# A change to a kernel

A Trainium2 kernel in Tile. Each change is traced through the code before it is run; then its result is given, and at the end why.

## The inputs

From the reference program:

~~~python
kernel_name = 'mk_gnn_ffn_d1_gnn_r16_9a5b85'
~~~

The reference program's inputs, by name, type and shape:

~~~text
x: float32 [3125, 256]
src: int32 [103125]
dst: int32 [103125]
L0_gnn_W_in: float32 [256, 256]
L0_gnn_b_in: float32 [256]
L0_gnn_W_out: float32 [256, 256]
L0_gnn_b_out: float32 [256]
L0_ffn_gamma: float32 [256]
L0_ffn_beta: float32 [256]
L0_ffn_Wr: float32 [256, 8]
L0_ffn_br: float32 [8]
L0_ffn_W1: float32 [8, 256, 512]
L0_ffn_b1: float32 [8, 512]
L0_ffn_W2: float32 [8, 512, 256]
L0_ffn_b2: float32 [8, 256]
~~~

## The kernel

This version passes the check below. Parts that the changes do not touch are left out, as marked.

~~~python
from contextlib import ExitStack
import concourse.bass as bass
import concourse.tile as tile
from concourse import mybir
from concourse.ap import dram_disjoint_views
from concourse.bass import ds
from concourse.masks import make_identity
from concourse._compat import with_exitstack
F32 = mybir.dt.float32
F16 = mybir.dt.float16
F32R = mybir.dt.float32r
BF16 = mybir.dt.bfloat16
I32 = mybir.dt.int32
# ... lines 14 to 16 left out
AX = mybir.AxisListType
P = 128
N = 3125
D = 256
NT = 25
LAST = N - (NT - 1) * P
HP = P // 2
ORDER = (*range(NT - 2), NT - 1, NT - 2)
NE = 103125
NCH = (NE + P - 1) // P
G = 12
NCP = NCH + G
CG = (NCH + P - 1) // P
CLAST = NCH - (CG - 1) * P
STEPS = 6
NE_X = 8
H = 512
HT = H // P
EPS = 1e-5
W = 16
HALF = 4
NH = NT * P // (W * HALF)
NG = NT * P // W // 2
CK = 5
CAP = CK * P
ROW = CAP + 8
SPAN = ((0, 8), (2, 12), (5, 16), (8, 16), (12, 16))
NEP = NCP * P
S = 5
SEEN = 20
SLOT = 256
ROUNDS = -(-N // SLOT)
ALL = ROUNDS * NE_X
NS = -(-2 * N // SLOT) + NE_X - 1
SOON = 4
NSLOT = 27 - SOON
READY = ((10 - SOON, 5), (16 - SOON, 10), (21 - SOON, 15), (24 - SOON, 20))
LIST = 27 * P
# ... lines 55 to 62 stand in the diff
def bcast(src, n):
    return bass.AP(tensor=src.tensor, offset=src.offset, ap=[[0, P], [1, n]])
def general_diffusion(tc, x, src_pm, dst_pm, dst_cm, w_in, b_in_pm, w_out, b_out_sb, eps_sb, ident, acc):
    nc = tc.nc
    gctx = ExitStack()
    work = gctx.enter_context(tc.tile_pool(name="g_work", bufs=2))
    const = gctx.enter_context(tc.tile_pool(name="g_const", bufs=1))
    dram = gctx.enter_context(tc.tile_pool(name="g_dram", bufs=1, space=bass.MemoryType.DRAM))
    t0 = const.tile([P, NT, D + 1], F32, name="g_t0")
    t1 = const.tile([P, NT, D], F32, name="g_t1")
    inv_deg = const.tile([P, NT], F32, name="g_inv_deg")
    w_in_sb = const.tile([P, 2, D], F32, name="g_w_in")
    nc.sync.dma_start(w_in_sb, w_in.rearrange("(k p) o -> p k o", p=P))
    w_out_sb = const.tile([P, 2, D], F32, name="g_w_out")
    nc.sync.dma_start(w_out_sb, w_out.rearrange("(k p) o -> p k o", p=P))
    adj = dram.tile([NT, P, NT * P], F32, name="g_adj")
    nc.vector.memset(t0[:, :, D:D + 1], 1.0)
    nc.vector.memset(acc[:, NT - 1, :], 0.0)
    for t in range(NT):
        rows = LAST if t == NT - 1 else P
        nc.sync.dma_start(acc[:rows, t, :], x[t * P:t * P + rows, :])
    with tc.tile_pool(name="g_ps_in", bufs=2, space=bass.MemoryType.PSUM) as ps:
        for t in range(NT):
            st = work.tile([P, 6], F32, name="st")
            nc.vector.bn_stats(st, acc[:, t, :])
            m2 = work.tile([P, 2], F32, name="m2")
            nc.vector.bn_aggr(m2, st)
            rs = work.tile([P, 1], F32, name="rs")
            nc.scalar.activation(rs, m2[:, 1:2], AF.Sqrt, bias=eps_sb, scale=1.0)
            nc.vector.reciprocal(rs, rs)
            xn = work.tile([P, D], F32, name="xn")
            nc.vector.tensor_scalar(xn, acc[:, t, :], m2[:, 0:1], rs,
                                    op0=ALU.subtract, op1=ALU.mult)
            pt = ps.tile([P, 2, P], F32, name="pt")
            for k in range(2):
                nc.tensor.transpose(pt[:, k, :], xn[:, k * P:(k + 1) * P], ident)
# ... lines 99 to 114 left out
    with tc.tile_pool(name="g_blocks", bufs=2) as blocks:
        with ExitStack() as build:
            keys = build.enter_context(tc.tile_pool(name="g_keys", bufs=1))
            lim = keys.tile([1, 2 * NT], I32, name="lim")
            with tc.tile_pool(name="g_range", bufs=1) as rng, \
                    tc.tile_pool(name="g_ps_r", bufs=1, space=bass.MemoryType.PSUM) as ps:
                dc = rng.tile([P, CG, P], I32, name="dc")
# ... lines 122 to 128 left out
                for g0, g1, n in ((0, CG - 1, P), (CG - 1, CG, CLAST)):
                    nc.vector.tensor_reduce(lo[:n, g0:g1], dc[:n, g0:g1, :], axis=AX.X, op=ALU.min)
                    nc.vector.tensor_reduce(hi[:n, g0:g1], dc[:n, g0:g1, :], axis=AX.X, op=ALU.max)
                first = rng.tile([P, NT], F32, name="first")
                nc.gpsimd.iota(first, pattern=[[P, NT]], base=0, channel_multiplier=0,
                               allow_small_or_imprecise_dtypes=True)
                after = rng.tile([P, NT], F32, name="after")
                nc.gpsimd.iota(after, pattern=[[P, NT]], base=P, channel_multiplier=0,
                               allow_small_or_imprecise_dtypes=True)
                up = rng.tile([P, CG], F32, name="up")
                nc.gpsimd.iota(up, pattern=[[P, CG]], base=1, channel_multiplier=1,
                               allow_small_or_imprecise_dtypes=True)
                down = rng.tile([P, CG], F32, name="down")
                nc.gpsimd.iota(down, pattern=[[-P, CG]], base=NCH, channel_multiplier=-1,
# ... lines 143 to 145 left out
                for g in range(CG):
                    m = work.tile([P, NT], F32, name="m")
                    nc.vector.tensor_scalar(m, after, lo[:, g:g + 1], None, op0=ALU.is_gt)
# ... lines 149 to 157 left out
                nc.vector.tensor_reduce(top, pe1, axis=AX.X, op=ALU.max)
# ... lines 159 to 166 left out
            with tc.tile_pool(name="g_ints", bufs=1) as ints:
                si = ints.tile([P, NCP], I32, name="si")
                nc.scalar.dma_start(si, src_pm)
                di = ints.tile([P, NCP], I32, name="di")
                nc.scalar.dma_start(di, dst_pm)
                a = ints.tile([P, NCP], I32, name="a")
                b = ints.tile([P, NCP], I32, name="b")
# ... lines 174 to 182 left out
            nc.gpsimd.iota(places, pattern=[[1, NT * P]], base=-(NT * P // 2),
                           channel_multiplier=0, allow_small_or_imprecise_dtypes=True)
            lanes = keys.tile([P, P], F16, name="lanes")
            nc.gpsimd.iota(lanes, pattern=[[1, P]], base=0, channel_multiplier=0,
# ... lines 187 to 189 left out
            hot = build.enter_context(tc.tile_pool(name="g_hot", bufs=2))
            ps_a = build.enter_context(tc.tile_pool(name="g_ps_a", bufs=1, space=bass.MemoryType.PSUM))
            spans = [(s, min(s + 512, NT * P)) for s in range(0, NT * P, 512)]
            for j in range(NT):
# ... lines 194 to 199 left out
                with tc.For_i(c0, c1, G) as c:
                    key = hot.tile([P, G], F32, name="key")
                    nc.vector.tensor_scalar(key, dhi[:, ds(c, G)], float(j), FAR,
                                            op0=ALU.not_equal, op1=ALU.mult)
                    nc.vector.tensor_add(key, key, kk[:, ds(c, G)])
                    lane = hot.tile([P, G], F32, name="lane")
                    nc.vector.tensor_copy(lane, slo[:, ds(c, G)])
# ... lines 207 to 216 left out
                blk = blocks.tile([P, NT * P], F32, name="blk")
                for n, (s, t) in enumerate(spans):
                    if n % 2:
                        nc.scalar.copy(blk[:, s:t], pa[:, s:t])
                    else:
                        nc.vector.tensor_copy(blk[:, s:t], pa[:, s:t])
                nc.sync.dma_start(adj[j, :, :], blk)
                pd = ps_a.tile([P, D + 1], F32, name="pd")
                for i in range(NT):
                    nc.tensor.matmul(pd, blk[:, i * P:(i + 1) * P], t0[:, i, :],
# ... lines 227 to 232 left out
        with tc.tile_pool(name="g_ps_d", bufs=3, space=bass.MemoryType.PSUM) as ps:
            for step in range(2, STEPS + 1):
                old, new = (t1, t0) if step % 2 == 0 else (t0, t1)
                with tc.For_i(0, NT, 1) as j:
                    blk = blocks.tile([P, NT * P], F32, name="blk")
                    nc.sync.dma_start(blk, adj[ds(j, 1), :, :].rearrange("a p n -> p (a n)"))
                    pd = ps.tile([P, D], F32, name="pd")
                    for i in range(NT):
                        nc.tensor.matmul(pd, blk[:, i * P:(i + 1) * P], old[:, i, :D],
                                         start=(i == 0), stop=(i == NT - 1))
                    deg = work.tile([P, 1], F32, name="deg")
                    nc.vector.tensor_copy(deg, inv_deg[:, ds(j, 1)])
                    term = work.tile([P, D], F32, name="term")
                    nc.vector.tensor_scalar(term, pd, deg, 1.0 / step, op0=ALU.mult, op1=ALU.mult)
                    if step < STEPS:
                        nc.vector.tensor_copy(new[:, ds(j, 1), :D].rearrange("p a d -> p (a d)"), term)
                    there = acc[:, ds(j, 1), :].rearrange("p a d -> p (a d)")
# ... lines 250 to 272 left out
):
    nc = tc.nc
    const = ctx.enter_context(tc.tile_pool(name="const", bufs=1))
    work = ctx.enter_context(tc.tile_pool(name="work", bufs=2))
    dram = ctx.enter_context(tc.tile_pool(name="dram", bufs=1, space=bass.MemoryType.DRAM))
# ... lines 278 to 280 left out
    keys = build.enter_context(tc.tile_pool(name="keys", bufs=1))
    before = ExitStack()
    prep = before.enter_context(tc.tile_pool(name="prep", bufs=1))
    ps = before.enter_context(tc.tile_pool(name="ps_k", bufs=2, space=bass.MemoryType.PSUM))
    diffuse, evens = ExitStack(), ExitStack()
    t1 = diffuse.enter_context(tc.tile_pool(name="odd", bufs=1, side="right")).tile(
        [P, NT, 2 * D], F32R, name="t1")
    t0 = evens.enter_context(tc.tile_pool(name="even", bufs=1, side="right")).tile(
        [P, NT, 2 * D], F32R, name="t0")
    intro = ExitStack()
    given = intro.enter_context(tc.tile_pool(name="given", bufs=1, side="right"))
    acc = const.tile([P, NT, D], F32, name="acc")
    nc.vector.memset(acc[:, NT - 1, :], 0.0)
    first_i = prep.tile([NG, NCH], I32, name="first_i")
    di = prep.tile([P, NCP], I32, name="di")
# ... lines 296 to 298 left out
    si = prep.tile([P, NCP], I32, name="si")
# ... lines 300 to 319 left out
    big = const.tile([1, 1], I32, name="big")
# ... lines 321 to 336 left out
    nc.gpsimd.iota(steps, pattern=[[1, count], [0, 2]], base=0, channel_multiplier=0,
# ... lines 338 to 340 left out
    for k, (a, b) in enumerate(SPAN):
# ... lines 342 to 347 left out
    for n, v in enumerate(cuts):
        nc.vector.memset(below_t[:, n:n + 1], 0.5 - v)
    sign_of = keys.tile([P, len(tests)], F32, name="sign_of")
    for n, (_, _, v) in enumerate(tests):
        nc.vector.memset(sign_of[:, n:n + 1], v)
    low = keys.tile([NG, 2], F32, name="low")
    nc.gpsimd.iota(low, pattern=[[NG * W, 2]], base=0, channel_multiplier=W,
# ... lines 355 to 358 left out
    nc.gpsimd.iota(digits, pattern=[[8, 2], [1, 8]], base=0, channel_multiplier=0,
                   allow_small_or_imprecise_dtypes=True)
    of_i = keys.tile([NG, 2, 2], I32, name="of_i")
    nc.gpsimd.iota(of_i[:, 0, :], pattern=[[NG, 2]], base=0, channel_multiplier=1)
# ... lines 363 to 367 left out
    nc.gpsimd.iota(upto, pattern=[[1, NT]], base=0, channel_multiplier=0,
                   allow_small_or_imprecise_dtypes=True)
    eighth = keys.tile([NG, 2, 8], F16, name="eighth")
    nc.vector.tensor_tensor(eighth, upto[:, None, :8].to_broadcast([NG, 2, 8]),
                            of[:, 0, :, None].to_broadcast([NG, 2, 8]), op=ALU.is_equal)
# ... lines 373 to 376 left out
    nc.vector.tensor_tensor(twice, upto[:, None, :8].to_broadcast([NG, 2, 8]),
                            again[:, 0, :, None].to_broadcast([NG, 2, 8]), op=ALU.is_equal)
    nc.vector.tensor_tensor(twice, twice, again[:, 1, :, None].to_broadcast([NG, 2, 8]), op=ALU.mult)
    nc.vector.tensor_add(eighth, eighth, twice)
    in_tile = keys.tile([NG, 2, NT], F16, name="in_tile")
    nc.vector.tensor_tensor(in_tile, upto[:, None, :].to_broadcast([NG, 2, NT]),
                            of[:, 1, :, None].to_broadcast([NG, 2, NT]), op=ALU.is_equal)
# ... lines 384 to 388 left out
    lane_i = prep.tile([P, NCP], I32, name="lane_i")
# ... lines 390 to 394 left out
    none = prep.tile([P, ends], F16, name="none")
    nc.vector.tensor_scalar(none, si[:, NCP - ends:], 0.0, 2048.0, op0=ALU.is_lt, op1=ALU.mult)
    nc.vector.tensor_add(part[:, 2, NCP - ends:], part[:, 2, NCP - ends:], none)
# ... lines 398 to 420 left out
    row_i = prep.tile([NG, 2, P], I32, name="row_i")
    for g in range(2):
        nc.gpsimd.indirect_dma_start(
            row_i[:, g, :], None, dst_cm,
            bass.IndirectOffsetOnAxis(ap=chunk_i[:, g:g + 1], axis=0))
# ... lines 426 to 430 left out
    nc.vector.scalar_tensor_tensor(start_i, chunk, float(P), within, op0=ALU.mult, op1=ALU.add)
# ... lines 432 to 435 left out
    for g in range(2):
        nc.gpsimd.indirect_dma_start(
            rec[:, g, :, :].rearrange("p n v -> p (n v)"), None, edges,
            bass.IndirectOffsetOnAxis(ap=start_i[:, g:g + 1], axis=0))
# ... lines 440 to 469 left out
    nc.vector.tensor_tensor(deg_at, deg_h[:, :, None, :].to_broadcast([NG, 2, 8, W]),
                            eighth[:, :, :, None].to_broadcast([NG, 2, 8, W]), op=ALU.mult)
# ... lines 472 to 500 left out
    hot = build.enter_context(tc.tile_pool(name="hot", bufs=2, reuse_waits="tile"))
    build.enter_context(tc.tile_pool(name="gap", bufs=1)).tile([P, 128], mybir.dt.uint8, name="gap")
    blocks = build.enter_context(tc.tile_pool(name="blocks", bufs=2, reuse_waits="tile"))
    ps_a = build.enter_context(tc.tile_pool(name="ps_a", bufs=2, space=bass.MemoryType.PSUM,
                                            reuse_waits="tile"))
    proj = intro.enter_context(tc.tile_pool(name="proj", bufs=1, side="right"))
    ps_o = intro.enter_context(tc.tile_pool(name="ps_o", bufs=1, space=bass.MemoryType.PSUM, side="right"))
    ps_t = intro.enter_context(tc.tile_pool(name="ps_t", bufs=2, space=bass.MemoryType.PSUM, side="right"))
# ... lines 509 to 557 left out
    ps_1 = build.enter_context(tc.tile_pool(name="ps_1", bufs=2, space=bass.MemoryType.PSUM,
                                            reuse_waits="tile"))
    ps_b = build.enter_context(tc.tile_pool(name="ps_b", bufs=1, space=bass.MemoryType.PSUM,
# ... lines 561 to 568 left out
    def checked():
        nc.vector.tensor_mul(found, found, sign_of)
        nc.vector.tensor_reduce(bad[:, 2:3], found, axis=AX.X, op=ALU.add)
# ... lines 572 to 574 left out
        nc.vector.tensor_reduce(bad1, bad, axis=AX.X, op=ALU.add)
# ... lines 576 to 578 left out
        nc.vector.tensor_reduce(bad2, pb[:1, :P], axis=AX.X, op=ALU.add)
        nc.vector.tensor_scalar(big, bad2, 0.5, None, op0=ALU.is_gt)
    def build_tile(j):
        blk = blocks.tile([P, NT * P], F32R, name="blk")
        by_dst = blk.rearrange("p (i q) -> p q i", q=P)
        for h in (2 * j, 2 * j + 1):
            if h * HALF * W >= N:
                half = blk.rearrange("p (i q) -> p i q", q=P)
                nc.vector.tensor_copy(half[:, :, HP:], half[:, :, :HP].bitcast(F32))
# ... lines 588 to 590 left out
            nc.vector.tensor_tensor(
                left.rearrange("p k a l u -> p (k a) l u"),
                steps[:, None, :P, :].to_broadcast([P, nl, P, 2]),
                lane[:, h, :, :].rearrange("p k (a u) -> p (k a) u", u=2)[:, :, None, :]
                .to_broadcast([P, nl, P, 2]), op=ALU.is_equal)
            right = []
            for k, (a, b) in enumerate(SPAN):
                m = (b - a) * NT
                r = hot.tile([P, HALF // 2, m, 2], BF16, name=f"right{k}")
                nc.vector.tensor_tensor(
                    r, steps[:, None, :m, :].to_broadcast([P, HALF // 2, m, 2]),
                    place[:, h, k, :].rearrange("p (a u) -> p a u", u=2)[:, :, None, :]
                    .to_broadcast([P, HALF // 2, m, 2]), op=ALU.is_equal)
                right.append(r)
            for a in range(HALF // 2):
                n = 2 * h + a
                pa = (ps_b if j > 1 and n % 3 == 2 else ps_a).tile([P, 2, 512], F32, name="pa")
                for u in range(2):
                    for k, (lo, hi) in enumerate(SPAN):
                        nc.tensor.matmul(pa[:, u, lo * NT:hi * NT], left[:, k, a, :, u],
                                         right[k][:, a, :, u], start=(k == 0), stop=(k == CK - 1),
                                         skip_group_check=True)
                q = ((h % 2) * HALF + 2 * a) * W
                nc.scalar.copy(
                    by_dst[:, q:q + 2 * W, :].rearrange("p (u q) i -> p u q i", u=2),
                    pa[:, :, :W * NT].rearrange("p u (q i) -> p u q i", i=NT))
        full = (NT - 1) * P
        nc.sync.dma_start(blk[HP:, full:].bitcast(F32), blk[:HP, full:].bitcast(F32))
        stored.append(nc.sync.dma_start(adj[j], blk.bitcast(F32)))
        return blk
    def finish(j, pd, step, new):
        inv = inv_deg[:, step - 1, j:j + 1]
        low = work.tile([P, D], F32, name="low")
        lows.append(nc.scalar.activation(low, pd[:, D:], AF.Copy, scale=inv))
        term = work.tile([P, D], F32, name="term")
        put = nc.vector.scalar_tensor_tensor(term, pd[:, :D], inv, low, op0=ALU.mult, op1=ALU.add)
        if new is not None and j < NT - 1:
            split(new[:, j, :], term)
        elif new is not None:
            stack(new, term, step == 1)
        if step > 1:
            put = nc.vector.tensor_add(acc[:, j, :], acc[:, j, :], term)
        return put
    lows = []
    def add_late(j, t, bias):
        term = early.tile([P, D], F32, name="early")
        part = t[:, j, :].bitcast(F32)
        nc.vector.tensor_add(term, part[:, :D], part[:, D:])
        if bias:
            nc.vector.tensor_add(term, term, b_out_sb)
# ... lines 641 to 662 stand in the diff
    blk = build_tile(0)
    for j in range(NT):
        if 2 <= j < 12:
            n = 2 * YK // 10
# ... lines 667 to 675 stand in the diff
            n = D if i == NT - 1 else 2 * D
            nc.tensor.matmul(pd[:, :n], blk[:, i * P:(i + 1) * P], t0[:, i, :n],
                             start=(i == 0), stop=(i == NT - 2), skip_group_check=True)
        last = finish(j, pd, 1, t1)
        if 8 <= j < 8 + len(tests):
            check_spans(j - 8)
        elif j == 8 + len(tests):
            checked()
        blk = ahead
    build.close()
    best = const.tile([P, NT, 8], F32, name="best")
    who = const.tile([P, NT, 8], U32, name="who")
    g0 = const.tile([P, NT], F32, name="g0")
    g1 = const.tile([P, NT], F32, name="g1")
    sched = const.tile([1, 2, NS], I32, name="sched")
    rare = const.tile([1, 1], I32, name="rare")
    used = const.tile([1, NE_X], I32, name="used")
    roots, placed = [], []
    def make_router(kept, stack, soon):
        const2 = kept.enter_context(tc.tile_pool(name="const2", bufs=1, side="right"))
        gp = kept.enter_context(tc.tile_pool(name="table", bufs=1, side="right"))
        rows_pool = stack.enter_context(tc.tile_pool(name="rows", bufs=2, side="right"))
        ps = stack.enter_context(tc.tile_pool(name="ps_o", bufs=1, space=bass.MemoryType.PSUM))
        ps_r = ps
        work2 = stack.enter_context(tc.tile_pool(name="work2", bufs=2))
        state = {}
        gamma_sb = const2.tile([P, D], F32, name="gamma_sb")
        nc.scalar.dma_start(gamma_sb, bcast(gamma, D))
        beta_sb = const2.tile([P, D], F32, name="beta_sb")
        nc.scalar.dma_start(beta_sb, bcast(beta, D))
        wr_sb = const2.tile([P, 2, NE_X], F32, name="wr_sb")
        nc.scalar.dma_start(wr_sb, wr.rearrange("(k p) e -> p k e", p=P))
        br_sb = const2.tile([P, NE_X], F32, name="br_sb")
        nc.scalar.dma_start(br_sb, bcast(br, NE_X))
        eps_eps = const2.tile([P, 1], F32, name="eps_eps")
        nc.vector.memset(eps_eps, EPS * EPS)
        lane_f = const2.tile([P, 1], F32, name="lane_f")
        nc.gpsimd.iota(lane_f, pattern=[[0, 1]], base=0, channel_multiplier=1,
                       allow_small_or_imprecise_dtypes=True)
        row_f = const2.tile([P, P], F32, name="row_f")
        nc.gpsimd.iota(row_f, pattern=[[1, P]], base=0, channel_multiplier=0,
                       allow_small_or_imprecise_dtypes=True)
        before = const2.tile([P, P], BF16, name="before")
        nc.vector.tensor_scalar(before, row_f, lane_f, None, op0=ALU.is_gt)
        after = const2.tile([P, P], F32, name="after")
        nc.vector.tensor_scalar(after, row_f, lane_f, None, op0=ALU.is_lt)
        ones_b = const2.tile([P, P], BF16, name="ones_b")
        nc.vector.memset(ones_b, 1.0)
        ids = const2.tile([P, NE_X], F32, name="ids")
        nc.gpsimd.iota(ids, pattern=[[1, NE_X]], base=0, channel_multiplier=0,
                       allow_small_or_imprecise_dtypes=True)
        lists = const2.tile([P, NE_X], F32, name="lists")
        nc.gpsimd.iota(lists, pattern=[[LIST, NE_X]], base=0, channel_multiplier=0,
                       allow_small_or_imprecise_dtypes=True)
        node = const2.tile([P, NT, 2], I32, name="node")
        nc.gpsimd.iota(node, pattern=[[1, NT], [YK, 2]], base=0, channel_multiplier=NT)
# ... lines 732 to 734 left out
        nc.gpsimd.iota(aside, pattern=[[P, 2]], base=NULL + 2 * SLOT, channel_multiplier=1,
# ... lines 736 to 738 left out
        one_i = gp.tile([ALL, 2], I32, name="one_i")
        nc.gpsimd.iota(one_i, pattern=[[0, 2]], base=0, channel_multiplier=1)
        nc.vector.tensor_scalar(one_i[:, 0:1], one_i[:, 0:1], 3, None, op0=ALU.arith_shift_right)
        nc.vector.tensor_scalar(one_i[:, 1:2], one_i[:, 1:2], NE_X - 1, None, op0=ALU.bitwise_and)
        from_row = gp.tile([ALL, 1], F32, name="from_row")
        nc.vector.tensor_scalar(from_row, one_i[:, 0:1], float(SLOT), None, op0=ALU.mult)
        piece = gp.tile([ALL, 3], F32, name="piece")
        nc.vector.memset(piece, 1.0)
        nc.vector.tensor_copy(piece[:, 1:2], one_i[:, 1:2])
        nc.vector.tensor_scalar(piece[:, 0:1], piece[:, 1:2], float(LIST), None, op0=ALU.mult)
        nc.vector.tensor_add(piece[:, 0:1], piece[:, 0:1], from_row)
        spare = gp.tile([1, NS], F32, name="spare")
        nc.vector.memset(spare, -float(NULL))
        nc.vector.memset(spare[:, NSLOT - 1:NSLOT], -float(NULL + SLOT))
        ours = gp.tile([ALL, NE_X], F32, name="ours")
        nc.vector.tensor_scalar(ours, ids[:ALL], piece[:, 1:2], None, op0=ALU.is_equal)
        row_of = gp.tile([ALL, ROUNDS, NE_X], F32, name="row_of")
        nc.gpsimd.iota(row_of, pattern=[[SLOT, ROUNDS], [0, NE_X]], base=0, channel_multiplier=0,
                       allow_small_or_imprecise_dtypes=True)
        turn = gp.tile([ALL, NS], F32, name="turn")
        nc.gpsimd.iota(turn, pattern=[[1, NS]], base=0, channel_multiplier=0,
                       allow_small_or_imprecise_dtypes=True)
        counts = const2.tile([P, NT // S + 1, NE_X], BF16, name="counts")
        nc.vector.memset(counts[:, 0, :], 0.0)
        done = const2.tile([ALL, SOON], F32, name="done")
# ... lines 764 to 766 left out
        def route(t):
            s = t % S
            if s == 0:
                state["xg"] = rows_pool.tile([P, S, 2, DX], F32, name="xg")
                nc.gpsimd.tensor_copy(
                    state["xg"][:, :, :, D:].bitcast(I32).rearrange("p s k a -> p s (k a)"), node[:, t:t + S, :])
            xg = state["xg"]
# ... lines 774 to 790 left out
            pl = ps_r.tile([P, NE_X], F32, name="pl")
            for k in range(2):
                nc.tensor.matmul(pl, xt[:, k, :], wr_sb[:, k, :], start=(k == 0), stop=(k == 1))
            lg = work2.tile([P, NE_X], F32, name="lg")
            nc.vector.tensor_add(lg, pl, br_sb)
            nc.vector.max(best[:, t, :], lg)
            nc.vector.max_index(who[:, t, :], best[:, t, :], lg)
            if s < S - 1:
                return
            g = t - s
            whof = work2.tile([P, S, 2], F32, name="whof")
            nc.vector.tensor_copy(whof, who[:, g:g + S, :2])
            eq = work2.tile([P, S, 2, NE_X], F32, name="eq")
            nc.vector.tensor_tensor(eq, ids[:, None, None, :].to_broadcast([P, S, 2, NE_X]),
                                    whof[:, :, :, None].to_broadcast([P, S, 2, NE_X]),
# ... lines 806 to 808 left out
            both = work2.tile([P, S, NE_X], BF16, name="both")
            nc.vector.tensor_add(both, eq[:, :, 0, :], eq[:, :, 1, :])
            so_far = counts[:, g // S, :]
            pp = ps_r.tile([P, S, NE_X], F32, name="pl")
            nc.tensor.matmul(pp, before, both, start=True, stop=False, skip_group_check=True)
            nc.tensor.matmul(pp, ones_b, so_far[:, None, :].to_broadcast([P, S, NE_X]),
                             start=False, stop=False, skip_group_check=True)
            for q in range(S - 1):
                nc.tensor.matmul(pp[:, q + 1:, :], ones_b,
                                 both[:, q:q + 1, :].to_broadcast([P, S - 1 - q, NE_X]),
                                 start=False, stop=(q == S - 2), skip_group_check=True)
            here = work2.tile([P, NE_X], F32, name="here")
            nc.vector.tensor_reduce(here, both.rearrange("p s e -> p e s"), axis=AX.X, op=ALU.add)
            nc.vector.tensor_add(routed, routed, here)
            nc.vector.tensor_copy(counts[:, g // S + 1, :], routed)
            if soon and t == SEEN - 1:
                ps1 = ps_r.tile([ALL, SOON], F32, name="pl")
                nc.tensor.matmul(ps1, ones_b[:, :ALL], counts[:, g // S + 1, :SOON], start=True, stop=True)
                nc.vector.tensor_scalar(done, ps1, float(SLOT), 2.0, op0=ALU.is_ge, op1=ALU.mult)
            at_row = work2.tile([P, S, NE_X], F32, name="at_row")
            nc.vector.tensor_tensor(at_row, pp, lists[:, None, :].to_broadcast([P, S, NE_X]),
                                    op=ALU.add)
            nc.vector.tensor_tensor(eq, eq, at_row[:, :, None, :].to_broadcast([P, S, 2, NE_X]),
                                    op=ALU.mult)
            to_f = work2.tile([P, S, 2], F32, name="to_f")
            nc.vector.tensor_reduce(to_f, eq, axis=AX.X, op=ALU.add)
            if t == NT - 1:
                nc.vector.tensor_add(to_f[:, s, :], to_f[:, s, :], aside)
            to = work2.tile([P, S, 2], U32, name="to")
            nc.vector.tensor_copy(to, to_f)
            for q in range(S):
                for k in range(2):
                    placed.append(nc.gpsimd.indirect_dma_start(
                        xs_at[2 * (g + q) + k],
                        bass.IndirectOffsetOnAxis(ap=to[:, q, k:k + 1], axis=0),
                        xg[:, q, k, :], None))
        def lists_end():
# ... lines 846 to 853 stand in the diff
            nc.vector.reciprocal(per, per)
            nc.vector.tensor_tensor(ahead, row_of, per[:, None, :].to_broadcast([ALL, ROUNDS, NE_X]),
                                    op=ALU.mult)
            nc.vector.tensor_add(ahead[:, 0, :SOON], ahead[:, 0, :SOON], done)
            ahead = ahead.rearrange("p k e -> p (k e)")
            junk = gp.tile([ALL, ALL], F32, name="junk")
            mine = gp.tile([ALL, 1], F32, name="mine")
            nc.vector.scalar_tensor_tensor(junk, ahead, 1.0, ident[:ALL, :ALL], op0=ALU.mult, op1=ALU.mult,
                                           accum_out=mine)
            less = gp.tile([ALL, 2], F32, name="less")
            nc.vector.tensor_scalar(junk, ahead, mine, None, op0=ALU.is_lt, op1=ALU.add,
                                    accum_out=less[:, 0:1])
            nc.vector.scalar_tensor_tensor(junk, ahead, mine, after[:ALL, :ALL], op0=ALU.is_equal,
                                           op1=ALU.mult, accum_out=less[:, 1:2])
            none = gp.tile([ALL, 1], F32, name="none")
            nc.vector.tensor_scalar(none, mine, 1.0, 1000.0, op0=ALU.is_ge, op1=ALU.mult)
            rank = gp.tile([ALL, 1], F32, name="rank")
            nc.vector.scalar_tensor_tensor(rank, less[:, 0:1], less[:, 1:2], none, op0=ALU.add,
                                           op1=ALU.add)
            hit = gp.tile([ALL, NS], F32, name="hit")
            nc.vector.tensor_scalar(hit, turn, rank, None, op0=ALU.is_equal)
            pq = ps_r.tile([1, 3, NS], F32, name="pl")
            for n in range(3):
                nc.tensor.matmul(pq[:, n, :], piece[:, n:n + 1], hit, start=True, stop=True)
            nothing = gp.tile([1, NS], F32, name="nothing")
# ... lines 879 to 899 stand in the diff
                "p (n e) -> p n e", e=NE_X)
            nc.tensor.matmul(pg, ones_b[:, :ALL], counts[:, 1:1 + len(READY), :], start=True, stop=True)
            sooner = gp.tile([ALL, len(READY), NE_X], F32, name="sooner")
            nc.vector.tensor_tensor(sooner, pg, ours[:, None, :].to_broadcast([ALL, len(READY), NE_X]),
                                    op=ALU.mult)
            upto = gp.tile([ALL, len(READY)], F32, name="upto")
            nc.vector.tensor_reduce(upto, sooner, axis=AX.X, op=ALU.add)
            late = gp.tile([ALL, len(READY) + 1], BF16, name="late")
            there = gp.tile([ALL, 1], F32, name="there")
            nc.vector.tensor_scalar(there, mine, 1.0, None, op0=ALU.is_lt)
            for n, (i, _) in enumerate((*READY, (NSLOT, NT))):
                if n < len(READY):
                    nc.vector.tensor_scalar(upto[:, n:n + 1], upto[:, n:n + 1], from_row, there,
                                            op0=ALU.is_gt, op1=ALU.mult)
                nc.vector.scalar_tensor_tensor(
                    late[:, n:n + 1], rank, float(i), upto[:, n:n + 1] if n < len(READY) else there,
                    op0=ALU.is_ge, op1=ALU.mult)
            po = ps_x.tile([P, 2, SLOT], F32, name="px")[:1, 0, :len(READY) + 1]
            nc.tensor.matmul(po, ones_b[:ALL, 0:1], late, start=True, stop=True)
# ... lines 919 to 924 stand in the diff
            nc.scalar.activation(g1, g1, AF.Exp)
# ... lines 926 to 932 stand in the diff
            got = sums.tile([P, b - a, D], F32, name=f"got{k}_{a}")
            on[k].dma_start(got, ys[k * YK:(k + 1) * YK, :].rearrange("(p t) d -> p t d", t=NT)[:, a:b, :])
            both.append(got)
        return both
    def summed(both, a, t, on):
        m, (one, two) = rows(t), both
        nc.vector.scalar_tensor_tensor(one[:m, t - a, :], one[:m, t - a, :], g0[:m, t:t + 1],
                                       acc[:m, t, :], op0=ALU.mult, op1=ALU.add)
        nc.vector.scalar_tensor_tensor(one[:m, t - a, :], two[:m, t - a, :], g1[:m, t:t + 1],
                                       one[:m, t - a, :], op0=ALU.mult, op1=ALU.add)
        on.dma_start(out[t * P:t * P + m, :], one[:m, t - a, :])
    units = []
    def stages(ffn, deep, ps_x, ps_h, ps_y, few=None, some=8):
        def turned(got):
            px = ps_x.tile([P, 2, SLOT], F32, name="px")
            for h in range(2):
                for k in range(2):
                    nc.tensor.transpose(px[:, k, h * P:(h + 1) * P], got[0][:, h, k * P:(k + 1) * P], ident)
            xt = ffn.tile([P, 2, SLOT], F32, name="xt", bufs=few)
            nc.vector.tensor_copy(xt, px)
            return xt
        def hidden(got, xt):
            ht = ffn.tile([P, HT, SLOT], F32, name="ht", bufs=few)
            for q in range(HT):
                ph = ps_h.tile([P, SLOT], F32, name="ph")
                for k in range(2):
                    p = nc.tensor.matmul(ph, got[1][:, k, q * P:(q + 1) * P], xt[:, k, :],
                                         start=(k == 0), stop=(k == 1))
                units[:] = p, nc.scalar.activation(ht[:, q, :], ph, AF.Gelu, bias=got[3][:, q:q + 1],
                                                   scale=1.0)
            return ht
        def results(i, got, ht):
            for h in range(2):
                py = ps_y.tile([P, D], F32, name="py")
                for q in range(HT):
                    nc.tensor.matmul(py, ht[:, q, h * P:(h + 1) * P], got[2][:, q, :],
                                     start=(q == 0), stop=(q == HT - 1))
                y = deep.tile([P, D], F32, name="y", bufs=some)
                put = nc.vector.tensor_add(y, py, got[4])
                nc.gpsimd.indirect_dma_start(
                    ys_at[2 * i + h],
                    bass.IndirectOffsetOnAxis(ap=got[0][:, h, D:].bitcast(U32), axis=0), y, None)
            return put
        return turned, hidden, results
    def soon_rows(pool):
        got = []
        for e in range(SOON):
            xr = pool.tile([P, 2, DX], F32, name="xr", bufs=SOON)
            nc.sync.dma_start(xr, xs[e * LIST:e * LIST + SLOT, :].rearrange("(h p) d -> p h d", p=P))
# ... lines 982 to 998 left out
    def experts(a, b, sums=None):
        with tc.tile_pool(name="deep", bufs=5, reuse_waits="tile") as deep, \
                tc.tile_pool(name="ffn", bufs=3, reuse_waits="tile") as ffn, \
                tc.tile_pool(name="ps_x", bufs=2, space=bass.MemoryType.PSUM, reuse_waits="tile") as ps_x, \
                tc.tile_pool(name="ps_h", bufs=3, space=bass.MemoryType.PSUM, reuse_waits="tile") as ps_h, \
                tc.tile_pool(name="ps_y", bufs=3, space=bass.MemoryType.PSUM, reuse_waits="tile") as ps_y:
            turned, hidden, results = stages(ffn, deep, ps_x, ps_h, ps_y)
            def load(i):
                r = nc.values_load(sched[0:1, 0, i:i + 1], engines=[mybir.EngineType.SP],
                                   min_val=0, max_val=NULL + SLOT)
                e = nc.values_load(sched[0:1, 1, i:i + 1], engines=[mybir.EngineType.SP],
                                   min_val=0, max_val=NE_X - 1)
                xr = deep.tile([P, 2, DX], F32, name="xr")
                nc.sync.dma_start(xr, xs[ds(r, SLOT), :].rearrange("(h p) d -> p h d", p=P))
                w1_sb = ffn.tile([P, 2, H], F32, name="w1_sb")
                nc.sync.dma_start(w1_sb, w1[ds(e, 1)].rearrange("a (k p) h -> p (a k) h", p=P))
                w2_sb = ffn.tile([P, HT, D], F32, name="w2_sb")
                nc.sync.dma_start(w2_sb, w2[ds(e, 1)].rearrange("a (q p) d -> p (a q) d", p=P))
                b1_sb = ffn.tile([P, HT], F32, name="b1_sb")
                nc.sync.dma_start(b1_sb, b1[:, ds(e * HT, HT)])
                b2_sb = ffn.tile([P, D], F32, name="b2_sb")
                d = nc.sync.dma_start(b2_sb, b2[ds(e, 1), :].to_broadcast([P, D]))
                return xr, w1_sb, w2_sb, b1_sb, b2_sb, d.ins
            gone, left = 0, []
            got = [load(i) for i in range(a, min(a + 2, b))]
            xt = turned(got[0])
            for i in range(a, b):
                if i + 2 < b:
                    got.append(load(i + 2))
                for n, t in READY if sums else ():
                    if i == n:
                        with tc.issue_after(got[-1][-1]):
                            both = results_of(sums, gone, t)
                        left += [(both, gone, q) for q in range(gone, t)]
                        gone = t
                ht = hidden(got[0], xt)
                if i + 1 < b:
                    xt = turned(got[1])
                y = results(min(i, NSLOT), got[0], ht)
                got = got[1:]
                if sums and i in (1, 2):
                    with tc.issue_after(y.ins), tc.issue_after(units[-1].ins), tc.issue_after(units[-2].ins):
                        guards(ps_x) if i == 1 else gates()
                if i not in [n for n, _ in READY]:
                    with tc.issue_after(y.ins), tc.issue_after(got[-1][-1] if got else y.ins):
                        for one in left[:2]:
                            summed(*one, nc.sync)
                    left = left[2:]
            if sums:
                for one in left:
                    summed(*one, nc.sync)
                for q, r in ((gone, gone + 2), (gone + 2, NT)):
                    both = results_of(sums, q, r, (nc.sync, nc.scalar))
                    for t in range(q, r):
                        summed(both, q, t, nc.scalar if t % 2 else nc.sync)
    steps = ExitStack()
    early = steps.enter_context(tc.tile_pool(name="early", bufs=1))
    ps_d = steps.enter_context(tc.tile_pool(name="ps_d", bufs=2, space=bass.MemoryType.PSUM,
                                              reuse_waits="tile"))
    blocks = steps.enter_context(tc.tile_pool(name="blocks2", bufs=4, reuse_waits="tile"))
    for step in range(2, STEPS + 1):
        old, new = (t1, t0) if step % 2 == 0 else (t0, t1)
# ... lines 1061 to 1067 stand in the diff
        for j in range(NT):
            blk = blocks.tile([P, NT * P], F32R, name="blk")
            block = nc.sync.dma_start(blk.bitcast(F32), adj[j])
            if step == STEPS and j == NT - 1:
                with tc.issue_after(block.ins):
# ... lines 1073 to 1080 stand in the diff
                with tc.issue_after(last.ins):
                    add_late(j, new, step == 2)
            pd = ps_d.tile([P, 2 * D], F32, name="pd")
            for n, i in enumerate(ORDER):
                m = D if i == NT - 1 else 2 * D
                put = nc.tensor.matmul(pd[:, :m], blk[:, i * P:(i + 1) * P], old[:, i, :m],
                                       start=(i == 0), stop=(i == NT - 2), skip_group_check=True)
                if step == STEPS and j and n == 19:
                    with tc.issue_after(put.ins):
# ... lines 1090 to 1096 stand in the diff
        xt = turned(got[0])
        for e in range(SOON):
            ht = hidden(got[e], xt)
            if e + 1 < SOON:
                xt = turned(got[e + 1])
# ... lines 1102 to 1108 stand in the diff
    with tc.tile_pool(name="sum", bufs=1, side="right", reuse_waits="tile") as sums:
        experts(0, NSLOT, sums)
    kept.close()
    diffuse.close()
    with tc.If(nc.values_load(rare[0:1, 0:1], min_val=0, max_val=1) > 0):
        with tc.If(nc.values_load(big[0:1, 0:1], min_val=0, max_val=1) > 0):
            general_diffusion(tc, x, src_pm, dst_pm, dst_cm, w_in, b_in_pm, w_out, b_out_sb, eps_sb,
                              ident, acc)
            with tc.tile_pool(name="seen", bufs=1) as once:
# ... lines 1118 to 1131 stand in the diff
        with tc.tile_pool(name="sum2", bufs=1) as sums:
            for a in range(0, NT, S):
                both = results_of(sums, a, a + S)
                for t in range(a, a + S):
                    summed(both, a, t, nc.sync)
def kernel(**inputs):
    import numpy as _np
    import concourse.bacc as _bacc
    import concourse.tile as _tile
    from concourse import mybir as _mybir
    from concourse.bass_utils import run_bass_kernel_spmd as _run
    a = {k: _np.asarray(v) for k, v in inputs.items()}
    src, dst = a["src"], a["dst"]
    full = NCP * P - NE
    given = {
        "x": a["x"],
        "src_pm": _np.pad(src, (0, full), constant_values=-1).reshape(NCP, P).T,
        "dst_pm": _np.pad(dst, (0, full), mode="edge").reshape(NCP, P).T,
        "dst_cm": _np.pad(dst, (0, NCH * P - NE), mode="edge").reshape(NCH, P),
        "w_in": a["L0_gnn_W_in"].T,
        "b_in": a["L0_gnn_b_in"],
        "w_out": a["L0_gnn_W_out"].T,
        "b_out": a["L0_gnn_b_out"],
        "gamma": a["L0_ffn_gamma"],
        "beta": a["L0_ffn_beta"],
        "wr": a["L0_ffn_Wr"],
        "br": a["L0_ffn_br"],
        "w1": a["L0_ffn_W1"],
        "b1": a["L0_ffn_b1"].reshape(NE_X * HT, P).T,
        "w2": a["L0_ffn_W2"],
        "b2": a["L0_ffn_b2"],
    }
    nc = _bacc.Bacc("TRN2", target_bir_lowering=False, num_devices=1)
    arrays, args = {}, []
    for name, v in given.items():
        v = _np.ascontiguousarray(v)
# ... lines 1168 to 1175 left out
~~~

## The check

Each version is built for the chip and then run in the instruction-level simulator with its race detector on. The run must end, and the outputs must be finite and agree with the reference within bounds. A version can fail by a data race, a semaphore race, a deadlock, NaN or inf, wrong values, a read of memory that it has not written, or a refusal by the build. The simulator fills memory that was never written with NaN and refuses most reads of bytes that still belong to an earlier tile. Tile gives a tile its slot at its first write; tiles of one tag take their slots in the order in which the code first writes them, while other ready work may be reordered; a deadlock over slots is found when the kernel is built.

## Change 1, to the kernel above

~~~diff
--- before.py
+++ after.py
@@ -55,8 +55,8 @@
 NULL = NE_X * LIST
 XROWS = NULL + 3 * SLOT
 YK = NT * P
-PADS = NE_X + 2 + SOON
-YROWS = 2 * YK + PADS * SLOT
+YROWS = 2 * YK + SLOT
+CLEAR = 6
 DX = D + 1
 MID = 1562.0
 FAR = 8192.0
@@ -641,22 +641,16 @@
         nc.vector.tensor_add(acc[:, j, :], acc[:, j, :], term)
     xs = nc.dram_tensor("xs", (XROWS, DX), F32, kind="Internal").ap()
     ys = nc.dram_tensor("ys", (YROWS, D), F32, kind="Internal").ap()
-    xs_at = dram_disjoint_views(xs, 2 * NT + NE_X + 1 + SOON)
+    xs_at = dram_disjoint_views(xs, 2 * NT + NE_X)
     ys_at = dram_disjoint_views(ys, 2 * (NS + SOON))
     idle = build.enter_context(tc.tile_pool(name="idle", bufs=1, side="right"))
-    def pad_piece(n):
-        row = idle_rows[n % 2]
-        nc.gpsimd.iota(row[:, :, D:].bitcast(I32), pattern=[[P, 2], [1, 1]], base=2 * YK + n * SLOT,
-                       channel_multiplier=1)
-        if n < NE_X + 2:
-            to = xs_at[2 * NT + NE_X][NULL + (n - NE_X) * SLOT:NULL + (n - NE_X + 1) * SLOT, :]
-        else:
-            e = n - NE_X - 2
-            to = xs_at[2 * NT + NE_X + 1 + e][e * LIST:e * LIST + SLOT, :]
-        nc.sync.dma_start(to.rearrange("(h p) d -> p h d", p=P), row)
-    idle_rows = [idle.tile([P, 2, DX], F32, name=f"row{n}") for n in range(2)]
-    for row in idle_rows:
-        nc.vector.memset(row, 0.0)
+    pad_rows = idle.tile([P, 2, DX], F32, name="pad_rows")
+    nc.vector.memset(pad_rows, 0.0)
+    nc.gpsimd.iota(pad_rows[:, :, D:].bitcast(I32), pattern=[[1, 2], [1, 1]], base=2 * YK,
+                   channel_multiplier=2)
+    def padded_rows(a, n):
+        nc.sync.dma_start(xs[a:a + n * SLOT, :].rearrange("(k p h) d -> p k (h d)", p=P, h=2),
+                          pad_rows.rearrange("p h d -> p (h d)")[:, None, :].to_broadcast([P, n, 2 * DX]))
     nought = idle.tile([P, D], F32, name="nought")
     nc.vector.memset(nought, 0.0)
     stored = []
@@ -667,9 +661,12 @@
             with tc.issue_after(stored[-1].ins):
                 nc.sync.dma_start(ys[(j - 2) * n:(j - 1) * n, :].rearrange("(a p) d -> p a d", p=P),
                                   nought[:, None, :].to_broadcast([P, n // P, D]))
-        elif 12 <= j < 12 + PADS - NE_X:
+        if 2 <= j < 2 + 2 * NE_X:
             with tc.issue_after(stored[-1].ins):
-                pad_piece(NE_X + j - 12)
+                padded_rows((j - 2) // 2 * LIST + (j - 2) % 2 * (CLEAR // 2) * SLOT, CLEAR // 2)
+        elif j == 2 + 2 * NE_X:
+            with tc.issue_after(stored[-1].ins):
+                padded_rows(NULL, 2)
         ahead = build_tile(j + 1) if j + 1 < NT else None
         pd = ps_1.tile([P, 2 * D], F32, name="pd")
         for i in ORDER:
@@ -846,8 +843,6 @@
             so_far = counts[:, NT // S, :]
             pb = ps_r.tile([ALL, NE_X], F32, name="pl")
             nc.tensor.matmul(pb, ones_b[:, :ALL], so_far, start=True, stop=True)
-            pn = ps_r.tile([1, NE_X], F32, name="pl")
-            nc.tensor.matmul(pn, ones_b[:, 0:1], so_far, start=True, stop=True)
             ahead = gp.tile([ALL, ROUNDS, NE_X], F32, name="ahead")
             per = gp.tile([ALL, NE_X], F32, name="per")
             nc.vector.tensor_scalar(per, pb, 1.0, None, op0=ALU.max)
@@ -879,21 +874,18 @@
             nc.vector.scalar_tensor_tensor(nothing, pq[:, 2, :], 1.0, spare, op0=ALU.subtract, op1=ALU.mult)
             nc.vector.tensor_tensor(sched[:, 0, :], pq[:, 0, :], nothing, op=ALU.add)
             nc.vector.tensor_copy(sched[:, 1, :], pq[:, 1, :])
+            state["rank"] = rank, mine, none
+        def padded(pad, pn):
+            nc.tensor.matmul(pn, ones_b[:, 0:1], counts[:, NT // S, :], start=True, stop=True)
             nc.vector.tensor_copy(used, pn)
-            state["rank"] = rank, mine, none
-        def padding(pad):
-            for h, some in enumerate(pad):
-                n = NE_X // len(pad)
-                nc.vector.memset(some, 0.0)
-                nc.gpsimd.iota(some[:, :, :, D:].bitcast(I32), pattern=[[SLOT, n], [1, 2], [1, 1]],
-                               base=2 * YK + h * n * SLOT, channel_multiplier=2)
-        def padded(pad):
+            nc.vector.memset(pad, 0.0)
+            nc.gpsimd.iota(pad[:, :, D:].bitcast(I32), pattern=[[1, 2], [1, 1]], base=2 * YK,
+                           channel_multiplier=2)
             for e in range(NE_X):
                 n = nc.values_load(used[0:1, e:e + 1], engines=[mybir.EngineType.SP],
                                    min_val=0, max_val=N)
                 nc.sync.dma_start(
-                    xs_at[2 * NT + e][ds(n + e * LIST, SLOT), :].rearrange("(p h) d -> p h d", p=P),
-                    pad[e * len(pad) // NE_X][:, e % (NE_X // len(pad))])
+                    xs_at[2 * NT + e][ds(n + e * LIST, SLOT), :].rearrange("(p h) d -> p h d", p=P), pad)
         def guards(ps_x):
             rank, mine, none = state["rank"]
             pg = ps_x.tile([P, 2, SLOT], F32, name="px")[:ALL, 0, :len(READY) * NE_X].rearrange(
@@ -919,6 +911,12 @@
             most = gp.tile([1, 1], F32, name="most")
             nc.vector.tensor_reduce(most, po, axis=AX.X, op=ALU.max)
             nc.vector.tensor_scalar(most, most, 0.5, None, op0=ALU.is_gt)
+            pn = ps_x.tile([P, 2, SLOT], F32, name="px")[:1, 0, :NE_X]
+            nc.tensor.matmul(pn, ones_b[:, 0:1], counts[:, NT // S, :], start=True, stop=True)
+            over = gp.tile([1, 1], F32, name="over")
+            nc.vector.tensor_reduce(over, pn, axis=AX.X, op=ALU.max)
+            nc.vector.tensor_scalar(over, over, CLEAR * SLOT + 0.5, None, op0=ALU.is_gt)
+            nc.vector.tensor_tensor(big, big, over, op=ALU.max)
             nc.vector.tensor_tensor(rare, most, big, op=ALU.max)
         def gates():
             nc.vector.tensor_sub(g1, best[:, :, 1], best[:, :, 0])
@@ -926,7 +924,7 @@
             nc.vector.tensor_scalar(g0, g1, 1.0, None, op0=ALU.add)
             nc.vector.reciprocal(g0, g0)
             nc.vector.tensor_mul(g1, g1, g0)
-        return route, lists_end, padding, padded, guards, gates
+        return route, lists_end, padded, guards, gates
     def results_of(sums, a, b, on=(nc.sync, nc.sync)):
         both = []
         for k in range(2):
@@ -1061,7 +1059,7 @@
         if step == STEPS:
             evens.close()
             kept, router, sooner = ExitStack(), ExitStack(), ExitStack()
-            route, lists_end, padding, padded, guards, gates = make_router(kept, router, True)
+            route, lists_end, padded, guards, gates = make_router(kept, router, True)
             pool = sooner.enter_context(tc.tile_pool(name="soon", bufs=2, side="right"))
             ps_s = sooner.enter_context(tc.tile_pool(name="ps_s", bufs=1, space=bass.MemoryType.PSUM, side="right"))
             ps_2 = sooner.enter_context(tc.tile_pool(name="ps_2", bufs=2, space=bass.MemoryType.PSUM, side="right"))
@@ -1073,8 +1071,6 @@
                     got = soon_rows(pool)
                     for e in range(2):
                         soon_weights(pool, got, e)
-                pad = [blocks.tile([P, NT * P], F32R, name="blk").bitcast(F32)[:, :NE_X * DX]
-                       .rearrange("p (e h d) -> p e h d", h=2, d=DX) for h in range(2)]
                 with tc.issue_after(got[1][-1].ins):
                     soon_weights(blocks.tile([P, NT * P], F32R, name="blk").bitcast(F32), got, 2)
             if step < 4:
@@ -1090,7 +1086,6 @@
                         route(j - 1)
             last = finish(j, pd, step, new if step < STEPS else None)
     route(NT - 1)
-    padding(pad)
     lists_end()
     turned, hidden, results = stages(pool, pool, ps_s, ps_2, ps_s, 1, 8)
     with tc.issue_after(put.ins), tc.issue_after(roots[-1].ins), tc.issue_after(placed[-1].ins):
@@ -1102,7 +1097,6 @@
             results(NS + e, got[e], ht)
             if e == 0:
                 soon_weights(pool, got, 3)
-                padded(pad)
     sooner.close()
     router.close()
     steps.close()
@@ -1118,14 +1112,14 @@
                 seen = once.tile([1, D], F32, name="seen")
                 nc.sync.dma_start(seen, ys[0:1, :])
             with ExitStack() as router:
-                route, lists_end, padding, padded, guards, gates = make_router(router, router, False)
-                pad = [router.enter_context(tc.tile_pool(name="pad", bufs=1)).tile(
-                    [P, NE_X, 2, DX], F32, name="pad")]
-                padding(pad)
+                route, lists_end, padded, guards, gates = make_router(router, router, False)
+                pad = router.enter_context(tc.tile_pool(name="pad", bufs=1)).tile([P, 2, DX], F32, name="pad")
+                pn = router.enter_context(tc.tile_pool(name="ps_n", bufs=1, space=bass.MemoryType.PSUM)).tile(
+                    [1, NE_X], F32, name="pn")
                 for t in range(NT):
                     route(t)
                 lists_end()
-                padded(pad)
+                padded(pad, pn)
                 gates()
             experts(0, NSLOT)
         experts(NSLOT, NS)
~~~

### Trace

1. Diff in order.
 - Constants: `PADS` goes, `YROWS` becomes `2 * YK + SLOT`, and `CLEAR = 6` arrives.
 - `xs_at` has 2·25+8 = 58 views. `pad_piece` and its two idle rows become one `pad_rows` tile and `padded_rows(a, n)`, which writes `xs` itself.
 - Step-1 loop: `padded_rows` runs at j = 2..17, then once at j = 18 for `NULL`.
 - `lists_end`: the `pn` matmul leaves.
 - `padding` and `padded` merge into `padded(pad, pn)`, with a single pad tile for all experts.
 - `guards`: a third `px` tile, `over`, and an update of `big`.
 - Step 6: two `blk` tiles used as pads go, and so do the calls `padding(pad)` and `padded(pad)`.
 - Rare branch: a small `pad` tile and a one-bank `ps_n` pool.

2. Does the early fill reach each row that is later read?
 - `YK` = 3200 and `LIST` = 3456. At j = 2, a = 0 and n = 3, so rows 0..767 are written. At j = 3, a = 768, so rows 768..1535.
 - At j = 10, a = 4·3456 = 13824. At j = 17, a = 7·3456+768 = 24960, ending at 25728, below `NULL` = 27648.
 - At j = 18, rows `NULL`..`NULL`+511 are written. Both spare starts, `NULL` and `NULL + SLOT`, are covered.
 - A list of c ≤ 1536 rows reads at most ceil(c/256)·256 ≤ 1536 rows, all filled. Larger c sets `over`, then `big`, then `rare`. An average list is 6250/8 = 781 rows, so no unwritten read appears here.

3. Is the fill DMA well formed? The destination `"(k p h) d -> p k (h d)"` has shape [128, n, 514], with rows 256k + 2p + h. The source is [128, 514] broadcast over n, with a repeat on the source side only. The Trainium skill's DMA page permits a repeated source and warns only about repeated destinations, and each destination row occurs once. `pad_rows` is written by `memset` and `iota` before the first call, and Tile tracks that tile.

4. Could a late fill overwrite a routed row? The fill goes through `xs` in step 1, and the scatters through `xs_at[2 * (g + q) + k]` in step 6. The expert loads read `xs[ds(r, SLOT)]` after scatters through views, so the base and its views must be related in the kernel's own use. The fill is an earlier write through the base, placed before five diffusion steps. Under that tracking it is a write-after-write dependency. View indices reach 49 for routing and 57 in `padded`, both below 58.

5. New operands in `guards`.
 - `pn = ps_x.tile([P, 2, SLOT]...)[:1, 0, :NE_X]` is 2·256·4 = 2048 bytes, one bank of the existing tag. The matmul takes bf16 `ones_b[:, 0:1]` and bf16 `counts`, giving [1, 8].
 - `over` is reduced from PSUM by VectorE, with one PSUM input. `big` is max(I32, F32) on VectorE, the dtype mix that `rare` also uses. `big` was written in `checked()`, before `build.close()`, and lives in `const`. The threshold 1536.5 is exact.
 - In the printed lines the rotation adds one short-lived tile, whose reader follows directly.

6. Removed blocks. Without the two pad `blk` tiles, the four-slot tag carries fewer claims. `used` now has its writer and reader together in `padded`. The five returned names match both unpackings. The rare branch adds one bank; the total cannot be formed, since some pool lines are left out.

7. What indices do pad rows carry now? `iota` gives `2 * YK` + 2p + h, so pad row m of every 256-row slot carries ys row 6400 + m mod 256. Within one 128-row half these are distinct, so one scatter names each row once. `YROWS` = 6656 contains 6400..6655.

8. Across slots, are those targets still distinct? The removed code gave each expert its own 256 rows (`pattern=[[SLOT, n], ...]` with base `2 * YK + h * n * SLOT`), and each `NULL` slot its own base `2 * YK + n * SLOT`. Now all experts and both spare slots name the same 256 rows. Every expert whose count is not a multiple of 256 has a partial last slot, and row 255 of that slot is a pad. So the h = 1 scatter of every such slot writes ys row 6655.

9. What orders two such scatters? They go through `ys_at[2 * i + h]`, two views per slot below `NSLOT` = 23. The views are declared disjoint, so Tile adds no dependency between them. The `y` tile has `bufs=8`: slot i's first `y` must wait for the scatter from slot i−4, so neighbouring slots get no wait from it. Both are issued from GpSimd. The Trainium skill's DMA page says that two DMAs on one engine or queue are not ordered in their writes, and that the completion semaphore is the ordering available.

10. Does another wait separate the tails? `results_of` reads the base `ys` at i = 6, 12, 17 and 20, which can order scatters before those points against scatters after. Between the scatters of i = 20, 21 and 22 no such read occurs.
 - `ahead` is row start over count, and `rank` sorts by it. A four-round list of 790 has its last slot at 768/790 = 0.97; a three-round list of 750 has its own at 512/750 = 0.68. Last slots therefore gather at the highest ranks, with spares after them.
 - Two of ranks 20..22 are almost surely tails or spares. With remainders 22 and 40, slots 21 and 22 write ys rows 6422..6655 and 6440..6655 through views 42..45 with no wait between them.

11. Is the overlap harmless in value? Rows 6400 and up are never read: `results_of` reads `ys[k*YK:(k+1)*YK]`, ending at 6399. Outputs stay right. The fault is ordering only, a write-write conflict on DRAM. The passing code kept these rows apart, and sent the late slots that repeat `NULL` through one shared view by `min(i, NSLOT)`. Both close exactly this conflict; the change removes the first.

12. Weighing. The fill, the guard and the shapes hold up. The remaining fault is the shared pad rows in `ys`, written by unordered scatters through views declared disjoint, on nearly any draw of inputs. Nothing in wrong values or NaN follows from it. The forecast is a data race between two result scatters of partial slots. The doubt is whether the detector compares the rows that indirect writes really touch, or trusts the views.

Verdict before the run: it fails with a data race (chance of passing: 33 in 100).

### Result

The version failed with a data race.

~~~text
RaceCondition: Single-core race (core 0)
WRITE(ys) without proper synchronization with prior op WRITE(ys) that updates DMASW1_49 to 192, but this WRITE only waited on DMASW1_49 >= 176. Both are SDMA packets (numbered per (queue, engine) ring, over the whole run, in the order their producers registered them): prior is packet #89 on SWDGE queue 0 (qPoolDynamic) engine 8; current is packet #91 on SWDGE queue 0 (qPoolDynamic) engine 8: same ring (engine 8), but no packet from #89 up to (not including) #91 carries DMB or WB, and a bit on the later packet itself orders nothing before it. Remedy: DMB or WB on the earlier packet (or one betw [cut]
Prior Instruction I-10381 :  PL DMACopy wait:S[DVE_49]>=1490 out=[dt.float32@ys_set:[[256, 6656], [1, 256]]] in=[dt.float32@y_10377_set:[[256, 128], [1, 256]], dt.uint32@xr_10176_set+513:[[514, 128], [1, 1]], R[Pool_last_index_10379]] queue=qPoolDynamic mode=Copy oob_is_err=True cce_op=AluOpType.bypass single_packet=False ant_dge_precooked=False  update:S[DMASW1_49]+=16
Current Instruction I-10461 :  PL DMACopy wait:S[DVE_49]>=1497 out=[dt.float32@ys_set:[[256, 6656], [1, 256]]] in=[dt.float32@y_10457_set:[[256, 128], [1, 256]], dt.uint32@xr_10250_set+513:[[514, 128], [1, 1]], R[Pool_last_index_10459]] queue=qPoolDynamic mode=Copy oob_is_err=True cce_op=AluOpType.bypass single_packet=False ant_dge_precooked=False  update:S[DMASW3_49]+=16
~~~

## Trying a fix

Steps 8 and 9 found it: I-10381 and I-10461 are the WRITE(ys) scatters, and neither waits for the other (DMASW1_49 >= 176, not 192). A repair can give each expert and spare slot its own `ys` pad rows, in the early fill and in `padded`.

~~~diff
--- before.py
+++ after.py
@@ -56,5 +56,6 @@
 XROWS = NULL + 3 * SLOT
 YK = NT * P
-YROWS = 2 * YK + SLOT
+PADS = 2 * NE_X + 2
+YROWS = 2 * YK + PADS * SLOT
 CLEAR = 6
 DX = D + 1
@@ -645,11 +646,13 @@
     ys_at = dram_disjoint_views(ys, 2 * (NS + SOON))
     idle = build.enter_context(tc.tile_pool(name="idle", bufs=1, side="right"))
-    pad_rows = idle.tile([P, 2, DX], F32, name="pad_rows")
-    nc.vector.memset(pad_rows, 0.0)
-    nc.gpsimd.iota(pad_rows[:, :, D:].bitcast(I32), pattern=[[1, 2], [1, 1]], base=2 * YK,
-                   channel_multiplier=2)
-    def padded_rows(a, n):
+    pad_rows = [idle.tile([P, 2, DX], F32, name=f"row{n}") for n in range(2)]
+    for row in pad_rows:
+        nc.vector.memset(row, 0.0)
+    def padded_rows(a, n, m):
+        row = pad_rows[m % 2]
+        nc.gpsimd.iota(row[:, :, D:].bitcast(I32), pattern=[[1, 2], [1, 1]], base=2 * YK + m * SLOT,
+                       channel_multiplier=2)
         nc.sync.dma_start(xs[a:a + n * SLOT, :].rearrange("(k p h) d -> p k (h d)", p=P, h=2),
-                          pad_rows.rearrange("p h d -> p (h d)")[:, None, :].to_broadcast([P, n, 2 * DX]))
+                          row.rearrange("p h d -> p (h d)")[:, None, :].to_broadcast([P, n, 2 * DX]))
     nought = idle.tile([P, D], F32, name="nought")
     nc.vector.memset(nought, 0.0)
@@ -664,8 +667,9 @@
         if 2 <= j < 2 + 2 * NE_X:
             with tc.issue_after(stored[-1].ins):
-                padded_rows((j - 2) // 2 * LIST + (j - 2) % 2 * (CLEAR // 2) * SLOT, CLEAR // 2)
+                padded_rows((j - 2) // 2 * LIST + (j - 2) % 2 * (CLEAR // 2) * SLOT, CLEAR // 2, j - 2)
         elif j == 2 + 2 * NE_X:
             with tc.issue_after(stored[-1].ins):
-                padded_rows(NULL, 2)
+                for k in range(2):
+                    padded_rows(NULL + k * SLOT, 1, 2 * NE_X + k)
         ahead = build_tile(j + 1) if j + 1 < NT else None
         pd = ps_1.tile([P, 2 * D], F32, name="pd")
@@ -880,7 +884,7 @@
             nc.vector.tensor_copy(used, pn)
             nc.vector.memset(pad, 0.0)
-            nc.gpsimd.iota(pad[:, :, D:].bitcast(I32), pattern=[[1, 2], [1, 1]], base=2 * YK,
-                           channel_multiplier=2)
             for e in range(NE_X):
+                nc.gpsimd.iota(pad[:, :, D:].bitcast(I32), pattern=[[1, 2], [1, 1]],
+                               base=2 * YK + e * SLOT, channel_multiplier=2)
                 n = nc.values_load(used[0:1, e:e + 1], engines=[mybir.EngineType.SP],
                                    min_val=0, max_val=N)
~~~

Each of the 18 fill pieces now carries its own 256 `ys` rows, 6400 up to 11007, inside `YROWS` = 11008. Only one slot per expert is partial, so no two tails meet, and the two spares differ. The second fill tile takes 2056 bytes per partition, as the passing kernel's pair did; Tile orders each `iota` after the DMA that read its tile. What remains is a fault this race hid, chiefly between the early fill and the scatters into `xs`. Chance of passing: 82 in 100.

The patched version passed the check.

The run confirms separate pad rows on the path it took; the patched version was not run on a chip. A cure: no wait between result scatters was added. Given up: the single index `iota`, and, in `padded`, one unchanged tile for all eight DMAs: each expert's `iota` now waits for the previous expert's DMA. In the printed code `padded` is called only in the branch under `big`, and the result does not show whether that branch ran. "2056 bytes" is one fill tile; the pair takes 4112. "Only one slot per expert is partial" fails for a soon list with under 256 rows by `SEEN`: its `results(NS + e)` shares pad rows with a tail in the first 768 rows.

## Why change 1 failed

Views declared disjoint are a promise that the index values have to keep wherever no other wait orders the writes: Tile adds no wait between them, and by the skill's DMA page a common queue does not order two writes. Before the change, `SLOT`-spaced bases kept that promise.

Only the checker objects: outputs come from `ys[k * YK:(k + 1) * YK]`, ending at row 6399, so either write order leaves them unchanged. That follows from the code.

The trace in hindsight. The forecast was right; steps 7 to 9 decided it.

The message prints no slot number, so step 10's pair, slots 21 and 22, is one possible pair and not shown to be the reported one.

Step 6 left its bank total open on left-out lines. The result settles step 12's doubt: the detector does not trust the declared views. The patched version keeps the views and makes the targets of different experts' tails differ.

To carry over. When a change alters the row indices of scatters through views declared disjoint, check that those which no other wait orders still write different rows, since Tile adds no wait between them and a common queue does not order their writes, even where nobody reads the rows.
